# A change to a kernel

A Trainium2 kernel in raw Bass. Each change is traced through the code before it is run; then its result is given, and at the end why.

## The inputs

From the reference program:

~~~python
kernel_name = 'mk_macaron_d1_jaxref_r8_83ef56'
~~~

The reference program's inputs, by name, type and shape:

~~~text
L0_attn_x: float32 [8, 512, 128]
L0_attn_wq: float32 [128, 128]
L0_attn_bq: float32 [128]
L0_attn_wk: float32 [128, 128]
L0_attn_bk: float32 [128]
L0_attn_wv: float32 [128, 128]
L0_attn_bv: float32 [128]
L0_attn_wo: float32 [128, 128]
L0_attn_bo: float32 [128]
L0_attn_gamma: float32 [128]
L0_attn_beta: float32 [128]
L0_ffn_router_w: float32 [64, 128]
L0_ffn_w_gate: float32 [64, 128, 96]
L0_ffn_w_up: float32 [64, 128, 96]
L0_ffn_w_down: float32 [64, 96, 128]
L0_ffn_ws_gate_up: float32 [128, 192]
L0_ffn_ws_down: float32 [96, 128]
~~~

## The kernel

This version passes the check below. Parts that the changes do not touch are left out, as marked.

~~~python
from contextlib import ExitStack
import concourse.bass as bass
from concourse import mybir
F32 = mybir.dt.float32
BF16 = mybir.dt.bfloat16
U32 = mybir.dt.uint32
ALU = mybir.AluOpType
ACT = mybir.ActivationFunctionType
X = mybir.AxisListType.X
P = 128
def macaron_kernel(nc, x_in, wq, bq, wk, bk, wv, bv, wo, bo, gamma, beta,
                   router_w, w_gate, w_up, w_down, ws_gate_up, ws_down, out):
    B, S, D = x_in.shape
    T = B * S
    NT = T // P
    E, _, F = w_gate.shape
    K8, C = 8, 64
    NP2 = E // 2
    GT = 4
    NG = NT // GT
    NACC = 4
    ACC = T + C
    XW = D + E
    H, HD = 16, 8
    HS = S // H
    NH = P // HS
    NPART = 3
    NR = NPART * NPART * HD
    MR = P - 2
    SCALE = float(HD) ** -0.5
    LN_EPS = 1e-5
    NBUF = 4
    NPB = 8
    AW = 19072
    assert 2 * NACC == NPB and NH * HS == P and C * 2 == P and T % (P * GT) == 0
    x_rows = x_in.rearrange("b s d -> (b s) d")
    out_rows = out.rearrange("b s d -> (b s) d")
    xw_dram = [nc.dram_tensor(f"dispatch_rows{p}", [T, XW], F32, kind="Internal").ap() for p in range(2)]
    parts_dram = nc.dram_tensor("qk_parts", [4, 2 * NPART, P, P], BF16, kind="Internal").ap()
    ctx_dram = nc.dram_tensor("ctx", [4, P, 512], F32, kind="Internal").ap()
    acc_dram = [nc.dram_tensor(f"routed_sums{p}", [NACC * ACC, D], F32, kind="Internal").ap() for p in range(2)]
    with ExitStack() as ctx:
        def sb(name, shape, dt=F32):
            return ctx.enter_context(nc.sbuf_tensor(name, shape, dt))
        def sem(name):
            return ctx.enter_context(nc.semaphore(name))
        def wait(eng, s, value):
            if isinstance(s, Event):
                s, value = s.sem, value + s.base
            if isinstance(value, int) and value <= 0:
                return
            eng.wait_ge(s, value)
        def wait_each(eng, *waits):
            ready, taken = [], []
            for s, value in waits:
                if isinstance(s, Event):
                    s, value = s.sem, value + s.base
                if not isinstance(value, int):
                    count = eng.alloc_register()
                    eng.reg_mov(count, value)
                    taken.append(count)
                    value = count
                elif value <= 0:
                    continue
                ready.append((s, value))
            for s, value in ready:
                eng.wait_ge(s, value)
            for count in taken:
                eng.free_register(count)
        def wait_apart(eng, *waits):
            wait_each(eng, (s_cst, 1), *waits)
        x_sb = sb("x_sb", [P, NT, D])
        z_sb = sb("z_sb", [P, NT * D])
        xT_all = z_sb[:]
        wg_sb = sb("wg_sb", [P, E, F])
        wu_sb = sb("wu_sb", [P, E, F])
        wd_sb = sb("wd_sb", [F, E, D])
        wsgu_sb = sb("wsgu_sb", [P, 2 * F])
        wsd_sb = sb("wsd_sb", [F, D])
        rw_sb = sb("rw_sb", [E, D])
        rwT = sb("rwT", [P, E])
        ident = sb("ident", [P, P])
        identb = sb("identb", [P, P], BF16)
        zeros = sb("zeros", [P, 10 * D])
        keyt = sb("keyt", [P, NT])
        slot_c = sb("slot_c", [P, 1])
        acc_off = sb("acc_off", [P, NP2])
        stats = sb("stats", [P, NT, 6])
        mv = sb("mv", [P, NT, 2])
        rstd = sb("rstd", [P, NT])
        xn_sb = sb("xn_sb", [P, 2, GT, D])
        arena = sb("arena", [P, AW])
        used = [0]
        def carve(words, start=None):
            if start is not None:
                used[0] = start
            a = used[0]
            used[0] += words
            assert used[0] <= AW, used[0]
            return arena[:, a:a + words]
        xT_r = [carve(GT * P) for _ in range(2)]
        d_r = [carve(GT * E) for _ in range(2)]
        e_r = [carve(GT * E) for _ in range(2)]
        top_r = [carve(GT * K8) for _ in range(2)]
        w_r = [carve(GT * E) for _ in range(2)]
        m_r = [carve(GT) for _ in range(2)]
        den_r = [carve(GT) for _ in range(2)]
        key = carve(NT * E)
        KT = carve(NT * E)
        cand = carve(C)
        merged = carve(2 * C)
        slots = carve(C)
        kc = carve(NP2)
        tokf = carve(NP2)
        emp = carve(NP2)
        gidx = carve(NP2).bitcast(U32)
        sidx = carve(NP2).bitcast(U32)
        NGB = 16
        gat = [carve(XW) for _ in range(NGB)]
        gT = [carve(2 * P) for _ in range(2)]
        sil = [carve(4 * C) for _ in range(2)]
        hid = [carve(4 * C) for _ in range(2)]
        NYB = 4
        y_r = [carve(D) for _ in range(NYB)]
        shh = [carve(GT * P) for _ in range(2)]
        QC = H * P
        q_st = [carve(QC // 2, 0 if i == 0 else None).bitcast(BF16) for i in range(NBUF)]
        k_st = [carve(QC // 2).bitcast(BF16) for i in range(NBUF)]
        p_r = [carve(H * HS) for _ in range(NPB)]
        v_all = carve(NBUF * NH * 4 * 32)
        v_r = [v_all[:, i * NH * 128:(i + 1) * NH * 128].rearrange("p (g k c) -> p g k c", g=NH, k=4) for i in range(NBUF)]
        acc_r = p_r
        shs = [xT_r[0], xT_r[1]]
        shu = [acc_r[0], acc_r[1]]
        shy = [acc_r[2], acc_r[3]]
        xn_r = [carve(P) for _ in range(2)]
        xTt_r = [carve(P) for _ in range(2)]
        qk_r = [carve(2 * P) for _ in range(2)]
        res_r = [carve(2 * P) for _ in range(2)]
        part_r = [carve(3 * P).bitcast(BF16) for _ in range(2)]
        ctx_r = [carve(H * HS) for _ in range(2)]
        num_r = [carve(P) for _ in range(2)]
        den2_r = [carve(P) for _ in range(2)]
        cT_r = [carve(P) for _ in range(2)]
        mx_r = [carve(NH * 4) for _ in range(2)]
        mhl_r = [carve(NH * 4).bitcast(BF16) for _ in range(2)]
        mT_r = [carve(2 * P).bitcast(BF16)[0:8, :] for _ in range(2)]
        def heads(stack, rows, g):
            return stack[rows, :].rearrange("r (c g) -> r c g", g=NH)[:, :, g]
        wqk_raw = sb("wqk_raw", [P, 2 * D])
        wqk_sb = sb("wqk_sb", [P, 2 * D])
        wv_sb = sb("wv_sb", [P, D])
        wo_sb = sb("wo_sb", [P, D])
        bqk_sb = sb("bqk_sb", [P, 2])
        bv_sb = sb("bv_sb", [P, 32])
        bo_sb = sb("bo_sb", [P, D])
        gamma_sb = sb("gamma_sb", [P, D])
        beta_sb = sb("beta_sb", [P, D])
        statz = sb("statz", [P, NT, 6])
        mvz = sb("mvz", [P, NT, 2])
        rstdz = sb("rstdz", [P, NT])
        negm = sb("negm", [P, NT])
        psum = ctx.enter_context(nc.psum_tensor("psum", [P, 8 * 512], F32))
        bank = [psum[:, i * 512:(i + 1) * 512] for i in range(8)]
        s_x = [sem(f"x_loaded{c}") for c in range(4)]
        s_wr = sem("router_loaded")
        s_wsh = sem("shared_loaded")
        s_wexp = sem("experts_loaded")
        s_cst = sem("constants_ready")
        s_cst1 = sem("constants_step")
        s_zero = sem("zeros_ready")
        s_rwp = sem("router_transposed")
        s_rws = sem("router_copied")
        s_acc0 = [sem(f"sums_zeroed{p}") for p in range(2)]
        s_out = sem("out_stored")
        totals = dict(stats_done=NT, var_ready=NT, eps_added=1, std_ready=1, rstd_ready=1,
                      xn_ready=NG, xT_in_psum=NG, xT_copied=2 * NG, logits_in_psum=NG, row_max=NG, shifted_logits=NT,
                      top8_found=NT, top8_marked=NT, keys_ready=NG, exp_ready=NG, masked_exp=NG, exp_sum=NG,
                      exp_recip=NG, weights_ready=NG, keys_transposed=4, keys_copied=4, list_step=38,
                      slots_transposed=1, indices_ready=1, shared_up_in_psum=NG, shared_up_copied=NG, shared_silu=NG, shared_hidden=NG,
                      shared_out_in_psum=NG, shared_out_copied=NG, shared_added=NG, x_centered=NG, slotsT_in_psum=NP2 // 2, slotsT_copied=NP2 // 2,
                      gate_up_in_psum=NP2 // 2, silu_ready=NP2 // 2, hidden_ready=NP2 // 2, y_in_psum=NP2 // 2,
                      y_weighted=2 * NP2, sums_step=2 * NG, sums_paired=NG, sums_added=NG)
        for i in range(2):
            totals[f"xn_stored{i}"] = totals[f"weights_stored{i}"] = 16 * NG // 2
            totals[f"scattered{i}"] = 16 * NP2 // 2
            totals[f"sums_loaded{i}"] = 16 * NACC * NG // 2
        for i in range(NGB):
            totals[f"gathered{i}"] = 16 * NP2 // NGB
        ffn_sems = {name: sem(name) for name in totals}
        class Event:
            def __init__(self, name, p):
                self.sem, self.base = ffn_sems[name], p * totals[name]
        class Ffn:
            def __init__(self, p):
                n = lambda s: Event(s, p)
                self.p = p
                self.stat, self.aggr, self.sd, self.rs = n("stats_done"), n("var_ready"), n("std_ready"), n("rstd_ready")
                self.ve = n("eps_added")
                self.xn, self.xtp, self.xts = n("xn_ready"), n("xT_in_psum"), n("xT_copied")
                self.lg, self.mx, self.d = n("logits_in_psum"), n("row_max"), n("shifted_logits")
                self.top, self.rep, self.key = n("top8_found"), n("top8_marked"), n("keys_ready")
                self.ex, self.es, self.den = n("exp_ready"), n("masked_exp"), n("exp_sum")
                self.rden, self.w = n("exp_recip"), n("weights_ready")
                self.cen = n("x_centered")
                self.xns = [n(f"xn_stored{i}") for i in range(2)]
                self.ws = [n(f"weights_stored{i}") for i in range(2)]
                self.ktp, self.kts = n("keys_transposed"), n("keys_copied")
                self.rnd = n("list_step")
                self.slp = n("slots_transposed")
                self.idx = n("indices_ready")
                self.shp, self.shs, self.shh = n("shared_up_in_psum"), n("shared_silu"), n("shared_hidden")
                self.shc = n("shared_up_copied")
                self.sho, self.shy, self.shx = n("shared_out_in_psum"), n("shared_out_copied"), n("shared_added")
                self.gat = [n(f"gathered{i}") for i in range(NGB)]
                self.gtp, self.gts = n("slotsT_in_psum"), n("slotsT_copied")
                self.gu, self.sil, self.hid = n("gate_up_in_psum"), n("silu_ready"), n("hidden_ready")
                self.y, self.ys = n("y_in_psum"), n("y_weighted")
                self.sca = [n(f"scattered{i}") for i in range(2)]
                self.accl = [n(f"sums_loaded{i}") for i in range(2)]
                self.pair = n("sums_paired")
                self.add, self.acca = n("sums_step"), n("sums_added")
        ffns = [Ffn(0), Ffn(1)]
        s_watt = sem("att_weights_loaded")
        s_wqk = sem("wqk_permuted")
        s_vini = sem("v_ring_filled")
        s_kini = sem("k_stacks_filled")
        s_vst = sem("v_ring_step")
        a_xc = sem("a_x_centered")
        a_stat, a_aggr, a_ve, a_sd, a_rs = sem("a_stats"), sem("a_var"), sem("a_eps"), sem("a_std"), sem("a_rstd")
        a_xn = sem("a_xn_ready")
        a_zb = sem("a_residual_ready")
        a_xb = sem("a_x_plus_beta")
        a_use = sem("a_misc_written")
# ... lines 235 to 255 left out
        def use(kind, t):
            if isinstance(t, int):
                return where[kind, t]
            return 5 * t + (where[kind, 10] - 50)
        def lap(n, r, ring, per):
            return n * (per // ring) + (per - r * (per // ring))
        block = ctx.enter_context(nc.Block())
        @block.sync
        def _(sp):
            for c in range(4):
                part = slice(c * NT // 4, (c + 1) * NT // 4)
                sp.dma_start(x_sb[:, part, :], x_rows.rearrange("(i p) d -> p i d", p=P)[:, part, :]).then_inc(s_x[c], 16)
            sp.dma_start(rw_sb[:], router_w).then_inc(s_wr, 16)
            sp.dma_start(wsgu_sb[:], ws_gate_up).then_inc(s_wsh, 16)
            sp.dma_start(wsd_sb[:], ws_down).then_inc(s_wsh, 16)
            sp.wait_ge(s_zero, 1)
            def zero_sums(p, part=0, parts=1):
                z = acc_dram[p].rearrange("(c p r) d -> c p (r d)", p=P, r=10)
                for c in range(part, z.shape[0], parts):
                    sp.dma_start(z[c], zeros[:]).then_inc(s_acc0[p], 16)
            sp.dma_start(wv_sb[:], wv).then_inc(s_watt, 16)
            sp.dma_start(wo_sb[:], wo.rearrange("(j d) n -> d j n", d=HD)).then_inc(s_watt, 16)
            for i, (w, b) in enumerate(((wq, bq), (wk, bk))):
                sp.dma_start(wqk_raw[:, i * D:(i + 1) * D], w).then_inc(s_watt, 16)
                sp.dma_start(bqk_sb[:, i:i + 1], b.rearrange("(j d o) -> d j o", d=HD, o=1), allow_slow_non_contiguous=True).then_inc(s_watt, 16)
            for jj in range(4):
                sp.dma_start(bv_sb[jj * 32:(jj + 1) * 32, :].rearrange("p (k d) -> p k d", k=4),
                             bv.rearrange("(o k jj d) -> jj o k d", o=1, k=4, jj=4)[jj].to_broadcast([32, 4, HD]))\
                  .then_inc(s_watt, 16)
            for t, b in ((bo_sb, bo), (gamma_sb, gamma), (beta_sb, beta)):
                sp.dma_start(t[:], b.rearrange("(o c) -> o c", o=1).to_broadcast([P, D])).then_inc(s_watt, 16)
            zero_sums(0, 0, 3)
            def ffn(f):
                rows = xw_dram[f.p].rearrange("(i p) c -> p i c", p=P)
                def store(g, r):
                    wait(sp, f.xn, g + 1)
                    sp.dma_start(rows[:, bass.ds(g * GT, GT), 0:D], xn_sb[:, r, :, :]).then_inc(f.xns[r].sem, 16)
                def store_w(g, r):
                    wait(sp, f.w, g + 1)
                    sp.dma_start(rows[:, bass.ds(g * GT, GT), D:XW], w_r[r].rearrange("p (i e) -> p i e", i=GT))\
                      .then_inc(f.ws[r].sem, 16)
                store(0, 0)
                store(1, 1)
                store_w(0, 0)
                if f.p == 0:
                    zero_sums(0, 1, 3)
                with sp.Fori(1, NG // 2) as i:
                    for r in range(2):
                        store(2 * i + r, r)
                        store_w(2 * i + (r - 1), 1 - r)
                store_w(NG - 1, 1)
                if f.p == 0:
                    zero_sums(0, 2, 3)
                    for w, t in ((w_gate, wg_sb), (w_up, wu_sb), (w_down, wd_sb)):
                        sp.dma_start(t[:], w.rearrange("e k n -> k e n")).then_inc(s_wexp, 16)
                wait(sp, f.shx, NG)
                wait(sp, f.sca[0], 16 * (NP2 // 2))
                wait(sp, f.sca[1], 16 * (NP2 // 2))
                accs = acc_dram[f.p].rearrange("(a t) d -> a t d", a=NACC)[:, 0:T, :].rearrange("a (i p) d -> a p i d", p=P)
                def load(g, r):
                    wait(sp, f.acca, g - 1)
                    for a in range(NACC):
                        sp.dma_start(acc_r[r * NACC + a].rearrange("p (i d) -> p i d", i=GT),
                                     accs[a, :, bass.ds(g * GT, GT), :]).then_inc(f.accl[r].sem, 16)
                def store_out(g):
                    wait(sp, f.acca, g + 1)
                    sp.dma_start(out_rows.rearrange("(i p) d -> p i d", p=P)[:, bass.ds(g * GT, GT), :],
                                 x_sb[:, bass.ds(g * GT, GT), :]).then_inc(s_out, 16)
                load(0, 0)
                load(1, 1)
                with sp.Fori(1, NG // 2) as i:
                    for r in range(2):
                        load(2 * i + r, r)
                        if f.p == 1:
                            store_out(2 * i + (r - 2))
                if f.p == 1:
                    store_out(NG - 2)
                    store_out(NG - 1)
                    sp.wait_ge(s_out, 16 * NG)
            def attention():
                def max_rows(t, r):
                    sp.wait_ge(a_read, use("m", t) + 1)
                    sp.dma_start(q_st[r][MR:P, :].rearrange("h (q c) -> h q c", q=4), mT_r[r % 2])\
                      .then_inc(a_mrow[r], 16)
                def stack_store(t, r):
                    sp.wait_ge(a_parts, t + 1)
                    sp.dma_start(parts_dram[r].rearrange("c p t -> p c t"),
                                 part_r[r % 2].rearrange("p (c t) -> p c t", t=P)).then_inc(a_pst, 16)
                def stack_load(t, r):
                    wait_each(sp, (a_ST, 16 * (t - 3)), (a_pst, 16 * t + 16))
                    parts = parts_dram[r].rearrange("c p t -> c (p t)")
                    for a in range(NPART):
                        rows = slice(a * NPART * HD, (a + 1) * NPART * HD)
                        sp.dma_start(q_st[r][rows, :], parts[a:a + 1].to_broadcast([NPART, P * P])).then_inc(a_stk[r], 16)
                    sp.dma_start(k_st[r][0:NR, :], parts[NPART:2 * NPART].rearrange("(o c) x -> o (c x)", o=1)
                                 .to_broadcast([NPART, NPART * P * P])).then_inc(a_stk[r], 16)
                def ctx_store(t, r):
                    sp.wait_ge(a_cx, t + 1)
                    sp.dma_start(ctx_dram[r], ctx_r[r % 2]).then_inc(a_cst, 16)
                def ctx_load(t, r):
                    wait_each(sp, (a_use, use("o", t - 2) + 1 if not isinstance(t, int) or t >= 2 else 0),
                              (a_cst, 16 * t + 16))
                    for k, dst in enumerate((num_r, den2_r)):
                        src = ctx_dram[r].rearrange("(g x) c -> g (x c)", g=NH)[:, k * HD * 512:(k + 1) * HD * 512]
                        sp.dma_start(dst[r % 2].rearrange("p (g s) -> p g s", g=NH),
                                     src.rearrange("g (p s) -> p g s", s=HS)).then_inc(a_cd[r % 2], 16)
                sp.wait_ge(s_vini, 2)
                sp.wait_ge(s_kini, 1)
                for t in range(3):
                    stack_store(t, t)
                    stack_load(t, t)
                stack_store(3, 3)
                max_rows(0, 0)
                def step(n, r, end=NT):
                    mid = not isinstance(n, int)
                    if mid or n + 3 < end:
                        stack_load(n + 3, (r + 3) % NBUF)
                    if mid or n + 1 < end:
                        max_rows(n + 1, (r + 1) % NBUF)
                    if mid or n >= 1:
                        ctx_store(n - 1, (r - 1) % NBUF)
                    if mid or n + 4 < end:
                        stack_store(n + 4, r)
                    if mid or n >= 1:
                        ctx_load(n - 1, (r - 1) % NBUF)
                for n in range(NBUF):
                    step(n, n)
                    zero_sums(1, n, NBUF)
                with sp.Fori(1, NT // NBUF - 1) as i:
                    for r in range(NBUF):
                        step(NBUF * i + r, r)
                for n in range(NT - NBUF, NT):
                    step(n, n % NBUF)
                ctx_store(NT - 1, (NT - 1) % NBUF)
                ctx_load(NT - 1, (NT - 1) % NBUF)
            ffn(ffns[0])
            attention()
            ffn(ffns[1])
        @block.gpsimd
        def _(pool):
            pool.memset(zeros[:], 0.0).then_inc(s_zero, 1)
            pool.memset(ident[:], 0.0).then_inc(s_cst1, 1)
            pool.memset(identb[:], 0.0).then_inc(s_cst1, 1)
            pool.wait_ge(s_cst1, 2)
            for t in (ident, identb):
                pool.affine_select(out=t[:], in_=t[:], compare_op=ALU.not_equal, fill=1.0, base=0,
                                   pattern=[[-1, P]], channel_multiplier=1).then_inc(s_cst, 1)
            f32 = dict(allow_small_or_imprecise_dtypes=True)
            pool.iota(keyt[:], pattern=[[-P, NT]], base=T, channel_multiplier=-1, **f32).then_inc(s_cst, 1)
            for half in range(2):
                rows = slice(half * C, (half + 1) * C)
                pool.wait_ge(s_cst, 3 + 2 * half)
                pool.iota(slot_c[rows, :], pattern=[[0, 1]], base=0, channel_multiplier=1, **f32).then_inc(s_cst, 1)
                pool.iota(acc_off[rows, :], pattern=[[0, NP2 // 2], [2 * ACC, 2]], base=half * ACC,
                          channel_multiplier=0, **f32).then_inc(s_cst, 1)
            def ffn(f):
                def normalise(g, r):
                    xn = xn_sb[:, r, :, :]
                    wait(pool, f.xns[r], 16 * ((g - r) // 2) if isinstance(g, int) else 8 * (g - r))
                    wait(pool, f.xtp, g - 1)
                    pool.tensor_tensor(xn, x_sb[:, bass.ds(g * GT, GT), :],
                                       mv[:, bass.ds(g * GT, GT), 0:1].to_broadcast([P, GT, D]),
                                       ALU.subtract).then_inc(f.cen.sem, 1)
                    wait(pool, f.cen, g + 1)
                    pool.tensor_tensor(xn, xn, rstd[:, bass.ds(g * GT, GT)].unsqueeze(2).to_broadcast([P, GT, D]),
                                       ALU.mult).then_inc(f.xn.sem, 1)
                pool.wait_ge(s_cst, 7)
                wait(pool, f.rs, 1)
                normalise(0, 0)
                normalise(1, 1)
                with pool.Fori(1, NG // 2) as i:
                    for r in range(2):
                        normalise(2 * i + r, r)
                def shared_mul(g, r):
                    wait(pool, f.shx, g - 1)
                    wait(pool, f.shs, g + 1)
                    wait(pool, f.shc, g + 1)
                    wait(pool, f.sho, g - 1)
                    pool.tensor_tensor(shh[r][0:F, :], shs[r][0:F, :], shu[r][0:F, :], ALU.mult).then_inc(f.shh.sem, 1)
                def shared_add(g, r):
                    wait(pool, f.shh, g + 2 if not isinstance(g, int) or g + 2 < NG else NG)
                    wait(pool, f.shy, g + 1)
                    xs = x_sb[:, bass.ds(g * GT, GT), :]
                    pool.tensor_tensor(xs, xs, shy[r].rearrange("p (i d) -> p i d", i=GT), ALU.add).then_inc(f.shx.sem, 1)
                shared_mul(0, 0)
                shared_mul(1, 1)
                shared_add(0, 0)
                with pool.Fori(1, NG // 2) as i:
                    for r in range(2):
                        shared_mul(2 * i + r, r)
                        shared_add(2 * i + (r - 1), 1 - r)
                shared_add(NG - 1, 1)
                wait(pool, f.shx, NG)
                wait(pool, f.idx, 1)
                for r in range(2):
                    wait(pool, f.xns[r], 16 * (NG // 2))
                    wait(pool, f.ws[r], 16 * (NG // 2))
                pool.wait_ge(s_acc0[f.p], 16 * (NACC * ACC // (P * 10)))
                def gather(k):
                    wait(pool, f.ys, 4 * ((k - NGB) // 2 + 1) if k >= NGB else 0)
                    pool.indirect_dma_start(out=gat[k % NGB], out_offset=None, in_=xw_dram[f.p],
                                            in_offset=bass.IndirectOffsetOnAxis(ap=gidx[:, k:k + 1], axis=0),
                                            ).then_inc(f.gat[k % NGB].sem, 16)
                LEAD = 12
                for k in range(LEAD):
                    gather(k)
                for k in range(NP2):
                    if k + LEAD < NP2:
                        gather(k + LEAD)
                    wait(pool, f.ys, 4 * (k // 2) + 2 * (k % 2) + 2)
                    wait(pool, f.sca[k % 2], 16 * (k // 2))
                    pool.indirect_dma_start(out=acc_dram[f.p], in_=y_r[k % NYB], in_offset=None,
                                            out_offset=bass.IndirectOffsetOnAxis(ap=sidx[:, k:k + 1], axis=0),
                                            compute_op=ALU.add).then_inc(f.sca[k % 2].sem, 16)
                def pair(g, r):
                    wait(pool, f.accl[r], 16 * NACC * ((g - r) // 2 + 1) if isinstance(g, int)
                                 else 8 * NACC * (g - r) + 16 * NACC)
                    a, b = acc_r[r * NACC + NACC - 2], acc_r[r * NACC + NACC - 1]
                    pool.tensor_tensor(a, a, b, ALU.add).then_inc(f.pair.sem, 1)
                if f.p == 1:
                    with pool.Fori(0, NG // 2) as i:
# ... lines 477 to 487 left out
            def clear_stacks():
                wait(pool, ffns[0].ys, 2 * NP2)
                for i in range(NBUF):
                    ins = pool.memset(q_st[i][:, :], 0.0)
                ins.then_inc(s_vini, 1)
                pool.memset(v_all, 0.0).then_inc(s_vst, 1)
                pool.wait_ge(s_vst, 1)
                pool.memset(v_all.rearrange("p (a c) -> p a c", c=32)[:, :, HD:2 * HD], 1.0).then_inc(s_vini, 1)
                pool.wait_ge(s_vini, 2)
            def center(t, r):
                xt = x_sb[:, bass.ds(t, 1), :].rearrange("p a d -> p (a d)")
                wait(pool, a_rs, 1 if isinstance(t, int) else 0)
                wait(pool, a_use, use("x", t - 2) + 1 if not isinstance(t, int) or t >= 2 else 0)
                pool.tensor_tensor(xn_r[r % 2], xt, mv[:, bass.ds(t, 1), 0].to_broadcast([P, D]), ALU.subtract)\
                    .then_inc(a_xc, 1)
                pool.wait_ge(a_xc, t + 1)
                pool.tensor_tensor(xn_r[r % 2], xn_r[r % 2], rstd[:, bass.ds(t, 1)].to_broadcast([P, D]), ALU.mult)\
                    .then_inc(a_xn, 1)
                pool.wait_ge(a_xn, t + 1)
                pool.tensor_tensor(z_sb[:, bass.ds(t * P, P)], xn_r[r % 2], bo_sb[:], ALU.add).then_inc(a_zb, 1)
                pool.tensor_tensor(xt, xt, beta_sb[:], ALU.add).then_inc(a_xb, 1)
            def split(t, r):
                p1, p2, p3 = [part_r[r % 2].rearrange("p (qk c t) -> p c qk t", qk=2, c=3)[:, c] for c in range(3)]
# ... lines 511 to 523 left out
                def prep(t, r):
                    center(t, r)
                    split(t, r)
# ... lines 527 to 541 left out
        def _(dve):
            def variance(first, last, stat, aggr, ve):
                inc = lambda ins, s: ins.then_inc(s.sem if isinstance(s, Event) else s, 1)
                for i in range(first, last):
                    wait(dve, stat, i + 1)
                    inc(dve.bn_aggr(mv[:, i, :], stats[:, i, :]), aggr)
                wait(dve, aggr, last)
                inc(dve.tensor_scalar(rstd[:, first:last], mv[:, first:last, 1], LN_EPS, None, ALU.add), ve)
            def inverse_std(first, last, count, sd, rs):
                wait(dve, sd, count)
                dve.reciprocal(rstd[:, first:last], rstd[:, first:last])\
                   .then_inc(rs.sem if isinstance(rs, Event) else rs, 1)
                wait(dve, rs, count)
            def v_copy(t, r):
                dve.wait_ge(a_use, use("v", t) + 1)
                wait(dve, a_PV, 4 * (t - 3))
                b = bv_sb[:].rearrange("p (k c) -> p k c", k=4).unsqueeze(1).to_broadcast([P, NH, 4, HD])
                dve.tensor_tensor(v_r[r][:, :, :, 0:HD], bank[7][:, 0:P].rearrange("p (g k c) -> p g k c", g=NH, k=4),
                                  b, ALU.add).then_inc(a_read, 1)
            def ffn(f):
                variance(0, NT, f.stat, f.aggr, f.ve)
                inverse_std(0, NT, 1, f.sd, f.rs)
                def route(g, r):
# ... lines 565 to 570 left out
                    dve.tensor_reduce(m_r[r], lg, X, ALU.max).then_inc(f.mx.sem, 1)
                    wait(dve, f.mx, g + 1)
                    for j in range(GT):
                        dve.tensor_scalar(d[:, j, :], lg[:, j, :], m_r[r][:, j:j + 1], -88.0,
                                          ALU.subtract, ALU.max).then_inc(f.d.sem, 1)
                    for j in range(GT):
                        wait_apart(dve, (f.d, g * GT + j + 1))
                        dve.max(top[:, j, :], d[:, j, :]).then_inc(f.top.sem, 1)
                    for j in range(GT):
                        wait_apart(dve, (f.top, g * GT + j + 1), (f.ex, g + 1))
                        dve.match_replace(d[:, j, :], top[:, j, :], d[:, j, :], 1.0).then_inc(f.rep.sem, 1)
                    wait(dve, f.rep, GT * (g + 1))
                    dve.scalar_tensor_tensor(out=kk[:, bass.ds(g * GT, GT), :], in0=d, scalar=0.5,
                                             in1=keyt[:, bass.ds(g * GT, GT)].unsqueeze(2).to_broadcast([P, GT, E]),
                                             op0=ALU.is_gt, op1=ALU.mult).then_inc(f.key.sem, 1)
                    dve.scalar_tensor_tensor(out=e_r[r], in0=d_r[r], scalar=0.5, in1=e_r[r],
                                             op0=ALU.is_gt, op1=ALU.mult).then_inc(f.es.sem, 1)
                    wait(dve, f.es, g + 1)
                    dve.tensor_reduce(den_r[r], e, X, ALU.add).then_inc(f.den.sem, 1)
                    wait(dve, f.den, g + 1)
                    dve.reciprocal(den_r[r], den_r[r]).then_inc(f.rden.sem, 1)
                    wait(dve, f.rden, g + 1)
                    wait(dve, f.ws[r], 16 * ((g - r) // 2) if isinstance(g, int) else 8 * (g - r))
                    dve.scalar_tensor_tensor(out=w_r[r].rearrange("p (j e) -> p j e", j=GT), in0=e, scalar=0.5,
                                             in1=den_r[r].unsqueeze(2).to_broadcast([P, GT, E]),
                                             op0=ALU.mult, op1=ALU.mult).then_inc(f.w.sem, 1)
                dve.wait_ge(s_cst, 7)
                route(0, 0)
                route(1, 1)
                with dve.Fori(1, NG // 2) as i:
                    for r in range(2):
                        route(2 * i + r, r)
                step = [0]
                def link(ins):
                    step[0] += 1
                    ins.then_inc(f.rnd.sem, 1)
                    wait(dve, f.rnd, step[0])
                def top_list(dst, src):
                    for c in range(0, C, 8):
                        link(dve.max(dst[:, c:c + 8], src))
                        if c + 8 < C:
                            link(dve.match_replace(src, dst[:, c:c + 8], src, 0.0))
                wait(dve, f.kts, 4)
                top_list(cand, KT)
                link(dve.tensor_copy(merged[0:E, 0:C], cand[0:E, :]))
                link(dve.tensor_copy(merged[0:E, C:2 * C], cand[E:2 * E, :]))
                top_list(slots[0:E, :], merged[0:E, :])
                wait(dve, f.slp, 1)
                both = bank[6][0:C, 0:E].rearrange("c (k two) -> c k two", two=2)
                link(dve.tensor_copy(kc[0:C, :], both[:, :, 0]))
                link(dve.tensor_copy(kc[C:P, :], both[:, :, 1]))
                link(dve.tensor_scalar(tokf, kc, -1.0, float(T), ALU.mult, ALU.add))
                link(dve.tensor_scalar(gidx, tokf, float(T - 1), None, ALU.min))
                link(dve.tensor_scalar(emp, kc, 0.0, slot_c[:, 0:1], ALU.is_equal, ALU.mult))
                link(dve.tensor_tensor(emp, emp, acc_off[:], ALU.add))
                dve.tensor_tensor(sidx, tokf, emp, ALU.add).then_inc(f.idx.sem, 1)
                def hidden(q):
                    r = q % 2
                    wait(dve, f.sil, q + 1)
                    wait(dve, f.y, q - 1)
                    dve.tensor_tensor(hid[r][0:F, :], sil[r][0:F, :], bank[2 + r][0:F, 4 * C:8 * C],
                                      ALU.mult).then_inc(f.hid.sem, 1)
                hidden(0)
                for q in range(NP2 // 2):
                    r = q % 2
                    if q + 1 < NP2 // 2:
                        hidden(q + 1)
                    wait(dve, f.y, q + 1)
                    for j in range(2):
                        k = 2 * q + j
                        wait(dve, f.sca[k % 2], 16 * ((k - NYB) // 2 + 1) if k >= NYB else 0)
                        for half in range(2):
                            rows = slice(half * C, (half + 1) * C)
                            col = D + 2 * k + half
                            dve.tensor_scalar(y_r[k % NYB][rows, :], bank[4 + r][rows, j * D:(j + 1) * D],
                                              gat[k % NGB][rows, col:col + 1], None, ALU.mult).then_inc(f.ys.sem, 1)
                def add(g, r):
                    xs = x_sb[:, bass.ds(g * GT, GT), :]
                    for a in range(NACC - 1):
                        if a == 0:
                            wait(dve, f.accl[r], 16 * NACC * ((g - r) // 2 + 1) if isinstance(g, int)
                                        else 8 * NACC * (g - r) + 16 * NACC)
                        else:
                            wait(dve, f.add, 2 * g + a)
                        if a == NACC - 2:
                            wait(dve, f.pair, g + 1)
                        src = acc_r[r * NACC + a].rearrange("p (i d) -> p i d", i=GT)
                        ins = dve.tensor_tensor(xs, xs, src, ALU.add)
                        ins.then_inc((f.add if a < NACC - 2 else f.acca).sem, 1)
                def next_stats(g):
                    wait(dve, f.acca, g + 1)
                    for j in range(GT):
                        dve.bn_stats(stats[:, bass.ds(g * GT + j, 1), :].rearrange("p a c -> p (a c)"),
                                     x_sb[:, bass.ds(g * GT + j, 1), :].rearrange("p a d -> p (a d)")).then_inc(a_stat, 1)
                if f.p == 1:
                    with dve.Fori(0, NG // 2) as i:
                        for r in range(2):
                            add(2 * i + r, r)
                    return
                for i in range(NBUF):
                    if i == 2:
                        wait(dve, f.sca[0], 16 * (NP2 // 2))
                        wait(dve, f.sca[1], 16 * (NP2 // 2))
                    ins = dve.memset(k_st[i][:, :], -1.0)
                ins.then_inc(s_kini, 1)
                dve.wait_ge(s_watt, 16 * 13)
                for i in range(2):
                    dve.tensor_copy(wqk_sb[:, i * D:(i + 1) * D].rearrange("k (d j) -> k d j", d=HD),
                                    wqk_raw[:, i * D:(i + 1) * D].rearrange("k (j d) -> k d j", d=HD)).then_inc(s_wqk, 1)
                for g in range(NG):
                    add(g, g % 2)
                    next_stats(g)
                    if g == 0:
# ... lines 684 to 690 left out
            def attention():
                variance(GT, NT, a_stat, a_aggr, a_ve)
                inverse_std(GT, NT, 2, a_sd, a_rs)
                def row_max(t, r, p):
                    dve.wait_ge(a_S, 8 * t + (p + 1))
                    src = psum[:, (p % 2) * 1024:(p % 2) * 1024 + 1024].rearrange("p (a k) -> p a k", a=2)
                    dve.tensor_reduce(mx_r[r % 2][:, 2 * p:2 * p + 2], src, X, ALU.max).then_inc(a_mx, 1)
                def max_high(t, r):
                    dve.wait_ge(a_mx, 8 * t + 8)
                    hl = mhl_r[r % 2].rearrange("p (g h q) -> p g h q", g=NH, h=2)
                    mx = mx_r[r % 2].rearrange("p (g q) -> p g q", g=NH)
                    dve.tensor_copy(hl[:, :, 0, :], mx).then_inc(a_hi, 1)
                def max_low(t, r):
                    dve.wait_ge(a_hi, t + 1)
                    hl = mhl_r[r % 2].rearrange("p (g h q) -> p g h q", g=NH, h=2)
                    mx = mx_r[r % 2].rearrange("p (g q) -> p g q", g=NH)
                    dve.tensor_tensor(hl[:, :, 1, :], mx, hl[:, :, 0, :], ALU.subtract).then_inc(a_hl, 1)
                def ctx_div(t, r):
                    dve.wait_ge(a_cd[r % 2], lap(t, r % 2, 2, 16 * 2))
                    dve.reciprocal(den2_r[r % 2], den2_r[r % 2]).then_inc(a_rc, 1)
                    dve.wait_ge(a_rc, t + 1)
                    wait(dve, a_use, use("o", t - 2) + 1 if not isinstance(t, int) or t >= 2 else 0)
                    dve.tensor_tensor(cT_r[r % 2], num_r[r % 2], den2_r[r % 2], ALU.mult).then_inc(a_ct, 1)
                def z_add(t):
                    dve.wait_ge(a_use, use("o", t) + 1)
                    dve.wait_ge(a_zb, t + 1)
                    z = z_sb[:, bass.ds(t * P, P)]
                    dve.tensor_tensor(z, bank[7][:, 0:P], z, ALU.add).then_inc(a_read, 1)
                def z_stats(t):
                    dve.wait_ge(a_read, use("o", t) + 1)
                    dve.bn_stats(statz[:, bass.ds(t, 1), :].rearrange("p a c -> p (a c)"),
                                 z_sb[:, bass.ds(t * P, P)]).then_inc(a_zs, 1)
# ... lines 723 to 761 left out
                dve.wait_ge(a_za, NT)
                dve.tensor_scalar(rstdz[:], mvz[:, :, 1], LN_EPS, None, ALU.add).then_inc(a_zve, 1)
                dve.wait_ge(a_zsd, 1)
                dve.reciprocal(rstdz[:], rstdz[:]).then_inc(a_zrs, 1)
# ... lines 766 to 769 left out
                for g in range(NG):
                    z = z_sb[:, g * GT * P:(g + 1) * GT * P].rearrange("p (i d) -> p i d", i=GT)
                    xs = x_sb[:, g * GT:(g + 1) * GT, :]
                    dve.wait_ge(a_fin1, g + 1)
                    dve.tensor_tensor(xs, xs, z, ALU.add).then_inc(a_fin, 1)
                    dve.wait_ge(a_fin, g + 1)
                    for t in range(g * GT, (g + 1) * GT):
# ... lines 777 to 787 left out
        def _(act):
            def ffn(f):
                wait(act, f.ve, 1)
                act.activation(rstd[:], rstd[:], ACT.Sqrt).then_inc(f.sd.sem, 1)
                def route(g, r):
                    wait(act, f.xtp, g + 1)
                    wait(act, f.lg, g - 1)
                    act.activation(xT_r[r], bank[r][:], ACT.Copy).then_inc(f.xts.sem, 1)
                    act.activation(xT_all[:, bass.ds(g * (GT * P), GT * P)], bank[r][:], ACT.Copy).then_inc(f.xts.sem, 1)
                    wait(act, f.d, GT * (g + 1))
                    wait(act, f.w, g - 1)
                    act.activation(e_r[r], d_r[r], ACT.Exp).then_inc(f.ex.sem, 1)
                route(0, 0)
                route(1, 1)
                with act.Fori(1, NG // 2) as i:
                    for r in range(2):
                        route(2 * i + r, r)
                for b in range(4):
                    wait(act, f.ktp, b + 1)
                    act.activation(KT[:, b * 512:(b + 1) * 512], bank[4 + b][:], ACT.Copy).then_inc(f.kts.sem, 1)
                def shared_up(g, r):
                    wait(act, f.shp, g + 1)
                    wait(act, f.shh, g - 1)
                    act.activation(shs[r][0:F, :], bank[r][0:F, :], ACT.Silu).then_inc(f.shs.sem, 1)
                    act.activation(shu[r][0:F, :], bank[2 + r][0:F, :], ACT.Copy).then_inc(f.shc.sem, 1)
                def shared_out(g, r):
                    wait(act, f.sho, g + 1)
                    wait(act, f.shx, g - 1)
                    act.activation(shy[r], bank[4 + r][:], ACT.Copy, scale=0.5).then_inc(f.shy.sem, 1)
                shared_up(0, 0)
                shared_up(1, 1)
                shared_out(0, 0)
                with act.Fori(1, NG // 2) as i:
                    for r in range(2):
                        shared_up(2 * i + r, r)
                        shared_out(2 * i + (r - 1), 1 - r)
                shared_out(NG - 1, 1)
                for q in range(NP2 // 2):
                    r = q % 2
                    wait(act, f.gtp, q + 1)
                    wait(act, f.gu, q - 1)
                    act.activation(gT[r], bank[r][:, 0:2 * P], ACT.Copy).then_inc(f.gts.sem, 1)
                    wait(act, f.gu, q + 1)
                    wait(act, f.hid, q - 1)
                    act.activation(sil[r][0:F, :], bank[2 + r][0:F, 0:4 * C], ACT.Silu).then_inc(f.sil.sem, 1)
            def attention():
                def std(first, last, count):
                    act.wait_ge(a_ve, count)
                    act.activation(rstd[:, first:last], rstd[:, first:last], ACT.Sqrt).then_inc(a_sd, 1)
                std(0, GT, 1)
                def xT_copy(t, r):
                    act.wait_ge(a_use, use("x", t) + 1)
                    act.activation(xTt_r[r % 2], bank[7][:, 0:P], ACT.Copy).then_inc(a_read, 1)
                def qk_copy(t, r):
                    act.wait_ge(a_use, use("q", t) + 1)
                    wait(act, a_parts, t - 1)
                    for i in range(2):
                        ins = act.activation(qk_r[r % 2][:, i * P:(i + 1) * P].rearrange("p (s g) -> p g s", g=NH),
                                             bank[7][:, i * P:(i + 1) * P].rearrange("p (g s) -> p g s", g=NH),
                                             ACT.Identity, bias=bqk_sb[:, i:i + 1])
                    ins.then_inc(a_read, 1)
                def max_copy(t, r):
                    act.wait_ge(a_use, use("m", t) + 1)
                    if not isinstance(t, int) or t >= 2:
                        act.wait_ge(a_mrow[(r - 2) % NBUF], lap(t - 2, (r - 2) % NBUF, NBUF, 16))
                    act.activation(mT_r[r % 2].rearrange("m (c g) -> m g c", g=NH),
                                   bank[7][0:8, 0:2 * P].bitcast(BF16).rearrange("m (g c) -> m g c", g=NH),
                                   ACT.Copy).then_inc(a_read, 1)
                def ctx_copy(t, r):
                    act.wait_ge(a_PV, 4 * t + 4)
                    if not isinstance(t, int) or t >= 2:
                        act.wait_ge(a_cd[r % 2], lap(t - 2, r % 2, 2, 16 * 2))
                    act.activation(ctx_r[r % 2], bank[6][:, :], ACT.Copy).then_inc(a_cx, 1)
# ... lines 861 to 900 left out
        def _(pe):
            def ffn(f):
                def route(g, r):
                    wait(pe, f.xn, g + 1)
                    wait(pe, f.xts, 2 * (g - 1))
                    for j in range(GT):
                        ins = pe.transpose(bank[r][:, j * P:(j + 1) * P], xn_sb[:, r, j, :], ident[:])
                    ins.then_inc(f.xtp.sem, 1)
                    wait(pe, f.xts, 2 * g + 1)
                    wait(pe, f.d, GT * (g - 1))
                    for j in range(GT):
                        ins = pe.matmul(bank[2 + r][:, j * E:(j + 1) * E], xT_r[r][:, j * P:(j + 1) * P], rwT[:],
                                        start=True, stop=True)
                    ins.then_inc(f.lg.sem, 1)
# ... lines 915 to 926 left out
                def up(g, r):
                    wait(pe, f.shc, g - 1)
                    pe.matmul(bank[r][0:F, :], wsgu_sb[:, 0:F], xT_all[:, bass.ds(g * (GT * P), GT * P)],
                              start=True, stop=True)
                    pe.matmul(bank[2 + r][0:F, :], wsgu_sb[:, F:2 * F], xT_all[:, bass.ds(g * (GT * P), GT * P)],
                              start=True, stop=True).then_inc(f.shp.sem, 1)
                def down(g, r):
                    wait(pe, f.shh, g + 1)
                    wait(pe, f.shy, g - 1)
                    for j in range(GT):
                        ins = pe.matmul(bank[4 + r][:, j * D:(j + 1) * D], shh[r][0:F, j * P:(j + 1) * P], wsd_sb[:],
                                        start=True, stop=True)
                    ins.then_inc(f.sho.sem, 1)
# ... lines 940 to 953 left out
                def slots_t(q):
                    r = q % 2
                    wait(pe, f.gts, q - 1)
                    for j in range(2):
                        k = 2 * q + j
                        wait(pe, f.gat[k % NGB], 16 * (k // NGB + 1))
                        ins = pe.transpose(bank[r][:, j * P:(j + 1) * P], gat[k % NGB][:, 0:D], ident[:])
                    ins.then_inc(f.gtp.sem, 1)
                def down_e(q):
# ... lines 963 to 965 left out
                    for j in range(2):
                        for half in range(2):
                            e = 4 * q + 2 * j + half
                            rows = slice(half * C, (half + 1) * C)
                            ins = pe.matmul(bank[4 + r][rows, j * D:(j + 1) * D],
                                            hid[r][0:F, (2 * j + half) * C:(2 * j + half + 1) * C], wd_sb[:, e, :],
                                            start=True, stop=True)
# ... lines 973 to 975 left out
                slots_t(0)
                for q in range(NP2 // 2):
                    r = q % 2
                    wait(pe, f.gts, q + 1)
# ... lines 980 to 984 left out
                    ins.then_inc(f.gu.sem, 1)
                    if q + 1 < NP2 // 2:
                        slots_t(q + 1)
                    if q:
                        down_e(q - 1)
                down_e(NP2 // 2 - 1)
            pe.wait_ge(s_cst, 2)
            pe.wait_ge(s_wr, 16)
            pe.transpose(bank[0][:, 0:E], rw_sb[:], ident[0:E, 0:E]).then_inc(s_rwp, 1)
            pe.wait_ge(s_rws, 1)
            def attention():
                def misc(kind, t):
                    i = use(kind, t)
                    wait(pe, a_read, i)
                def xT(t, r):
                    pe.wait_ge(a_xn, t + 1)
                    misc("x", t)
                    pe.transpose(bank[7][:, 0:P], xn_r[r % 2], ident[:]).then_inc(a_use, 1)
                def qk(t, r):
                    misc("q", t)
                    for i in range(2):
                        ins = pe.matmul(bank[7][:, i * P:(i + 1) * P], wqk_sb[:, i * D:(i + 1) * D], xTt_r[r % 2],
                                        start=True, stop=True)
                    ins.then_inc(a_use, 1)
                def v(t, r):
                    misc("v", t)
                    for g in range(NH):
                        for jj in range(4):
                            ins = pe.matmul(bank[7][jj * 32:(jj + 1) * 32, g * 32:(g + 1) * 32],
                                            xTt_r[r % 2][:, g * HS:(g + 1) * HS],
                                            wv_sb[:].rearrange("e (k jj d) -> e jj k d", k=4, jj=4)[:, jj, :, :],
                                            start=True, stop=True, tile_position=(0, jj * 32))
                    ins.then_inc(a_use, 1)
                def maxT(t, r):
                    pe.wait_ge(a_hl, t + 1)
                    misc("m", t)
                    for g in range(NH):
                        ins = pe.transpose(bank[7][0:8, g * P // 2:(g + 1) * P // 2].bitcast(BF16),
                                           mhl_r[r % 2][:, 8 * g:8 * g + 8], identb[:])
                    ins.then_inc(a_use, 1)
                def proj(t, r):
                    pe.wait_ge(a_ct, t + 1)
                    misc("o", t)
                    pe.matmul(bank[7][:, 0:D], cT_r[r % 2], wo_sb[:], start=True, stop=True).then_inc(a_use, 1)
                def scores(t, r, tau):
                    g, qt = tau // 4, tau % 4
                    if tau == 0:
                        pe.wait_ge(a_stk[r], lap(t, r, NBUF, 16 * (NPART + 1)))
                    if tau % 2 == 0:
                        wait(pe, a_mx, 8 * t + (tau // 2 - 1))
                    rows = slice(0, MR)
                    ins = pe.matmul(bank[tau % 4][:, :], heads(q_st[r], rows, g)[:, qt * P:(qt + 1) * P],
                                    heads(k_st[r], rows, g), start=True, stop=True)
                    if tau % 2:
                        ins.then_inc(a_S, 1)
                def scores_t(t, r, tau):
                    kt, g = tau // 4, tau % 4
                    if tau == 0:
                        pe.wait_ge(a_mrow[r], lap(t, r, NBUF, 16))
                    wait(pe, a_P, 16 * t + (tau - 1))
                    rows = slice(0, P)
                    keys = heads(k_st[r], rows, g)[:, kt * P:(kt + 1) * P]
                    pe.matmul(bank[4 + tau % 2][:, :], keys, heads(q_st[r], rows, g), start=True, stop=True)\
                      .then_inc(a_ST, 1)
                def pv(t, r, kt):
                    pe.wait_ge(a_P, 16 * t + (4 * kt + 4))
                    if kt == 0:
                        wait(pe, a_cx, t)
                        pe.wait_ge(a_read, use("v", t) + 1)
                    for g in range(NH):
                        ins = pe.matmul(bank[6][32 * g:32 * g + 32, :], v_r[r][:, g, kt, :], p_r[(4 * kt + g) % NPB],
                                        start=(kt == 0), stop=(kt == 3), tile_position=(0, 32 * g))
                    ins.then_inc(a_PV, 1)
# ... lines 1058 to 1078 left out
                pe.wait_ge(s_wqk, 2)
                wait(pe, ffns[0].ys, 2 * NP2)
                def prep(t):
                    xT(t, t)
                    qk(t, t)
                    if t < 3:
                        v(t, t)
# ... lines 1086 to 1107 left out
_INS = ["L0_attn_x", "L0_attn_wq", "L0_attn_bq", "L0_attn_wk", "L0_attn_bk", "L0_attn_wv", "L0_attn_bv", "L0_attn_wo",
        "L0_attn_bo", "L0_attn_gamma", "L0_attn_beta", "L0_ffn_router_w", "L0_ffn_w_gate", "L0_ffn_w_up",
        "L0_ffn_w_down", "L0_ffn_ws_gate_up", "L0_ffn_ws_down"]
def kernel(**inputs):
# ... lines 1112 to 1116 left out
    for name in _INS:
        a = np.ascontiguousarray(inputs[name])
        arrays[f"in_{name}"] = a
        args.append(nc.dram_tensor(f"in_{name}", a.shape, mybir.dt.from_np(a.dtype), kind="ExternalInput").ap())
    out = nc.dram_tensor("out_x", inputs["L0_attn_x"].shape, F32, kind="ExternalOutput").ap()
# ... lines 1122 to 1125 left out
~~~

## The check

Each version is built for the chip and then run in the instruction-level simulator with its race detector on. The run must end, and the outputs must be finite and agree with the reference within bounds. A version can fail by a data race, a semaphore race, a deadlock, NaN or inf, wrong values, a read of memory that it has not written, or a refusal by the build. The simulator fills memory that was never written with NaN and refuses most reads of bytes that still belong to an earlier tile.

## Change 1, to the kernel above

~~~diff
--- before.py
+++ after.py
@@ -85,6 +85,9 @@
         keyt = sb("keyt", [P, NT])
         slot_c = sb("slot_c", [P, 1])
         acc_off = sb("acc_off", [P, NP2])
+        row_p = sb("row_p", [P, NP2], U32)
+        row_i = sb("row_i", [P, NP2], U32)
+        rowf = sb("rowf", [P, NP2])
         stats = sb("stats", [P, NT, 6])
         mv = sb("mv", [P, NT, 2])
         rstd = sb("rstd", [P, NT])
@@ -176,7 +179,7 @@
         totals = dict(stats_done=NT, var_ready=NT, eps_added=1, std_ready=1, rstd_ready=1,
                       xn_ready=NG, xT_in_psum=NG, xT_copied=2 * NG, logits_in_psum=NG, row_max=NG, shifted_logits=NT,
                       top8_found=NT, top8_marked=NT, keys_ready=NG, exp_ready=NG, masked_exp=NG, exp_sum=NG,
-                      exp_recip=NG, weights_ready=NG, keys_transposed=4, keys_copied=4, list_step=38,
+                      exp_recip=NG, weights_ready=NG, keys_transposed=4, keys_copied=4, list_step=41,
                       slots_transposed=1, indices_ready=1, shared_up_in_psum=NG, shared_up_copied=NG, shared_silu=NG, shared_hidden=NG,
                       shared_out_in_psum=NG, shared_out_copied=NG, shared_added=NG, x_centered=NG, slotsT_in_psum=NP2 // 2, slotsT_copied=NP2 // 2,
                       gate_up_in_psum=NP2 // 2, silu_ready=NP2 // 2, hidden_ready=NP2 // 2, y_in_psum=NP2 // 2,
@@ -311,7 +314,7 @@
                 wait(sp, f.shx, NG)
                 wait(sp, f.sca[0], 16 * (NP2 // 2))
                 wait(sp, f.sca[1], 16 * (NP2 // 2))
-                accs = acc_dram[f.p].rearrange("(a t) d -> a t d", a=NACC)[:, 0:T, :].rearrange("a (i p) d -> a p i d", p=P)
+                accs = acc_dram[f.p].rearrange("(a t) d -> a t d", a=NACC)[:, 0:T, :].rearrange("a (p i) d -> a p i d", p=P)
                 def load(g, r):
                     wait(sp, f.acca, g - 1)
                     for a in range(NACC):
@@ -405,7 +408,7 @@
             for half in range(2):
                 rows = slice(half * C, (half + 1) * C)
                 pool.wait_ge(s_cst, 3 + 2 * half)
-                pool.iota(slot_c[rows, :], pattern=[[0, 1]], base=0, channel_multiplier=1, **f32).then_inc(s_cst, 1)
+                pool.iota(slot_c[rows, :], pattern=[[0, 1]], base=1, channel_multiplier=1, **f32).then_inc(s_cst, 1)
                 pool.iota(acc_off[rows, :], pattern=[[0, NP2 // 2], [2 * ACC, 2]], base=half * ACC,
                           channel_multiplier=0, **f32).then_inc(s_cst, 1)
             def ffn(f):
@@ -623,7 +626,10 @@
                 link(dve.tensor_scalar(gidx, tokf, float(T - 1), None, ALU.min))
                 link(dve.tensor_scalar(emp, kc, 0.0, slot_c[:, 0:1], ALU.is_equal, ALU.mult))
                 link(dve.tensor_tensor(emp, emp, acc_off[:], ALU.add))
-                dve.tensor_tensor(sidx, tokf, emp, ALU.add).then_inc(f.idx.sem, 1)
+                link(dve.tensor_scalar(row_p[:], gidx, P - 1, NT.bit_length() - 1, ALU.bitwise_and, ALU.logical_shift_left))
+                link(dve.tensor_scalar(row_i[:], gidx, P.bit_length() - 1, None, ALU.logical_shift_right))
+                link(dve.tensor_tensor(rowf[:], row_p[:], row_i[:], ALU.add))
+                dve.tensor_tensor(sidx, rowf[:], emp, ALU.add).then_inc(f.idx.sem, 1)
                 def hidden(q):
                     r = q % 2
                     wait(dve, f.sil, q + 1)
~~~

### Trace

1. The hunks in order.
 - New SBUF tensors `row_p`, `row_i` (U32) and `rowf` (F32), each `[P, NP2]`.
 - `list_step` goes from 38 to 41, which moves the base of the second pass's `f.rnd`.
 - In `ffn` on the sync queue, the read view of `acc_dram` changes from `(i p)` to `(p i)`.
 - `slot_c` gets `base=1` instead of 0.
 - Vector adds three linked instructions: and/shift left into `row_p`, shift right into `row_i`, and add into `rowf`. The `sidx` add now reads `rowf` instead of `tokf`.

2. Sizes come first. `KT` is carved with `NT * E` words and filled by four copies of 512 columns, so `NT * E` = 2048. `cand` holds two halves on the partitions, `cand[0:E, :]` and `cand[E:2 * E, :]`, and `kc[0:C]` reads `bank[6][0:C, 0:E]`. With E = 64, NT = 32 and T = 4096. The zeroing check agrees: ACC = 4160, NACC*ACC = 16640, and 16640/1280 = 13 whole chunks. `x_sb` holds D = 128 columns per token block. NT = 32 is a power of two, so `NT.bit_length() - 1` is 5, and `P.bit_length() - 1` is 7.

3. Space, because the arena is large. F = 128 would put the three expert weights at 98304 bytes; with arena, x and z that is 207360, and `zeros` and `xn_sb` would then take it over the roughly 208 KiB that the Trainium skill's SBUF page calls usable. The passing kernel therefore implies a smaller F. With F = 96: experts 81920, x and z 32768, arena 76288, the tensors from `wsgu_sb` to `xn_sb` about 13500, attention weights and statistics about 6000. The sum is about 210500 bytes. The growth is 3*32*4 = 384 bytes, giving about 210900 of about 212,800. It fits.

4. Does the new total match the increments? `top_list` issues 8 max and 7 match_replace, 15 links. Twice that is 30, plus two `merged` copies gives 32. Then come two `kc` copies, `tokf`, `gidx`, and two for `emp`: 38. Three more make 41. The last add increments `f.idx`, not `f.rnd`. In pass 0 the waits run 1 to 41. In pass 1 the base is 41, so waits run 42 to 82. Each `link` waits for its own step, so the counter cannot run ahead. The constant is right.

5. What does the key hold? `keyt` is `T - P*i - p`, so `tokf = T - kc` is the token i*128 + p. An empty slot has `kc` = 0, `tokf` = 4096, and `gidx` = min(4096, 4095) = 4095. `gidx` is a U32 view written from an fp32 result, so it holds true integers, and its link wait at step 36 precedes the bit instructions.

6. The new row: `(gidx & 127) << 5` is p*32, `gidx >> 7` is i, and `rowf` is p*32 + i.
 - Token 0: 0.
 - Token 1: p=1, i=0, row 32.
 - Token 2000: p=80, i=15, row 2575.
 - Token 4095: p=127, i=31, row 4064+31 = 4095.
 The map is a bijection on 0 to 4095, so distinct tokens keep distinct rows within a scatter.

7. Do empty slots still avoid real rows? `rowf` for an empty slot is 4095, since it comes from the clamped `gidx`. `emp` multiplies `is_equal` by `slot_c`, now 1 to 64 in each half, because `channel_multiplier=1` counts within the `rows` slice. The row becomes 4096 to 4159, plus `acc_off`. ACC is 4160, so the last is inside its own section, and each empty slot in a half has its own row. With the old base of 0, slot 0 would have hit row 4095; `base=1` is what closes that. A filled slot multiplies by zero, so it is unaffected.

8. Does the reader agree? `accs` slices `0:T` of each section, then splits as `a (p i) d`, so row p*32+i goes to partition p, block i. `x_sb` loads with `(i p)`, so its partition p, block i is token i*128+p. For group g=0 on partition 1, rows 32 to 35 hold tokens 1, 129, 257, 385, which are the tokens in `x_sb[1, 0:4]`. The middle group g=4 reads i=16 to 19; the last, g=7, reads 28 to 31. They match in both passes, as `accs` is built inside `ffn(f)`. Each partition reads one contiguous 2 KiB run.

9. Could another user of the old numbering remain? The gather uses `gidx` into `xw_dram`, whose store stays `(i p)`, and `gidx` itself is not altered. Zeroing covers all rows whatever their order. The scatter takes only `sidx`. In the printed lines nobody else reads `acc_dram`. The output store from `x_sb` stays `(i p)`.

10. Are the operands legal and exact? The bitwise ops take U32 in and U32 out, and both ops of the first are bit operations with integer immediates 127 and 5. The Trainium skill's DVE operand page says bit-vector mode passes raw bits and takes an immediate as a raw pattern, so these are exact if the integers are encoded as integers, which their Python type suggests. The `rowf` add converts U32 to fp32; values below 4096 are well under 2^24. The final sum, at most 3*4160+4159 = 16639, is exact too. All operands start at partition 0, so the two-input adds have no quadrant mismatch.

11. Ordering: `row_p` and `row_i` are written before `rowf` reads them, with `link` waits after each. `rowf` is waited for before `sidx`. Pool reads `gidx` and `sidx` only after `wait(pool, f.idx, 1)`, which follows everything on Vector. In pass 1, `rowf` is rewritten; the pass 0 read finished before `f.idx`, on which gathers, scatters, `accl` and Vector's own `add` depend. Scatter to load order is still held by the two `f.sca` waits of `16 * (NP2 // 2)`, and scatters still wait for their parity's predecessor. `slot_c` is covered by `dve.wait_ge(s_cst, 7)`.

12. Weighing up: producer, dump rows and reader all move together, and the semaphore total follows. The riskiest access is the permuted read of `acc_dram`, closed by `rowf` = p*NT+i feeding `sidx`. What is left is the builder's treatment of the integer immediates. The forecast is a pass.

Verdict before the run: it passes the check (chance of passing: 91 in 100).

### Result

The version passed the check. It also gave the right result on a Trainium2 chip.

## Why change 1 passed

A near version failed with a data race:

~~~text
RaceCondition: Single-core race (core 0)
WRITE(arena) without proper synchronization with prior op READ(arena) that updates scattered1 to 256, but this WRITE only waited on scattered1 >= 240. The prior op is SDMA packets on SWDGE queue 0 (qPoolDynamic) engines 0,1,2,3,4,5,6,7,8,9,10,11,12,13,14,15 (#63 on engine 0).
Prior Instruction I-1137 :  PL DMACopy out=[dt.float32@routed_sums0_set:[[128, 16640], [1, 128]]] in=[dt.float32@arena_set+12240:[[19072, 128], [1, 128]], dt.uint32@arena_set+7151:[[19072, 128], [1, 1]], R[Pool_last_index_1135]] queue=qPoolDynamic mode=Copy oob_is_err=True cce_op=AluOpType.add single_packet=False ant_dge_precooked=False  update:S[scattered1]+=16
[cut]
~~~

From that version to this one:

~~~diff
--- before.py
+++ after.py
@@ -86,4 +86,7 @@
         slot_c = sb("slot_c", [P, 1])
         acc_off = sb("acc_off", [P, NP2])
+        row_p = sb("row_p", [P, NP2], U32)
+        row_i = sb("row_i", [P, NP2], U32)
+        rowf = sb("rowf", [P, NP2])
         stats = sb("stats", [P, NT, 6])
         mv = sb("mv", [P, NT, 2])
@@ -116,7 +119,4 @@
         gidx = carve(NP2).bitcast(U32)
         sidx = carve(NP2).bitcast(U32)
-        row_p = carve(NP2).bitcast(U32)
-        row_i = carve(NP2).bitcast(U32)
-        rowf = carve(NP2)
         NGB = 16
         gat = [carve(XW) for _ in range(NGB)]
@@ -627,8 +627,8 @@
                 link(dve.tensor_scalar(emp, kc, 0.0, slot_c[:, 0:1], ALU.is_equal, ALU.mult))
                 link(dve.tensor_tensor(emp, emp, acc_off[:], ALU.add))
-                link(dve.tensor_scalar(row_p, gidx, P - 1, NT.bit_length() - 1, ALU.bitwise_and, ALU.logical_shift_left))
-                link(dve.tensor_scalar(row_i, gidx, P.bit_length() - 1, None, ALU.logical_shift_right))
-                link(dve.tensor_tensor(rowf, row_p, row_i, ALU.add))
-                dve.tensor_tensor(sidx, rowf, emp, ALU.add).then_inc(f.idx.sem, 1)
+                link(dve.tensor_scalar(row_p[:], gidx, P - 1, NT.bit_length() - 1, ALU.bitwise_and, ALU.logical_shift_left))
+                link(dve.tensor_scalar(row_i[:], gidx, P.bit_length() - 1, None, ALU.logical_shift_right))
+                link(dve.tensor_tensor(rowf[:], row_p[:], row_i[:], ALU.add))
+                dve.tensor_tensor(sidx, rowf[:], emp, ALU.add).then_inc(f.idx.sem, 1)
                 def hidden(q):
                     r = q % 2
~~~

The place where it could most easily have broken is the arena layout, which attention carves again from word 0. Recounting with T=4096, D=128, E=64: `sidx` ends at word 7152, `gat` takes 3072 words, `gT`, `sil` and `hid` 512 each, so `y_r[3]` occupies 12144 to 12271. Attention's `v_all` starts at 8192 + 8*512 = 12288. `y_r[3]` thus lies inside `p_r[7]`, refilled as `acc_r` only after `wait(sp, f.sca[1], 16 * (NP2 // 2))`, that is 256.

The near version carved three 32-word buffers after `sidx`. That pushed `y_r[3]` to 12240 to 12367, 80 words into `v_all`. The message agrees: the scatter reads `arena_set+12240`, with its index at 7151, column 31 of `sidx`. The WRITE's instruction is cut; it is likely `pool.memset(v_all, 0.0)`. `clear_stacks` waits for `ffns[0].ys`, not for the last scatter, and Pool's last scatter wait is 16*15 = 240. `sb("row_p", ...)` and its two companions leave the carved offsets unchanged.

The rule comes from the code and the message: compute may not overwrite the source of an unfinished DMA until a wait or an explicit drain shows that DMA finished.

The trace in hindsight. The forecast was right, but its steps never recounted the arena overlay, where the near version broke. Steps 6 to 8 decided the value question: writer and reader use the same row p*32+i, and empty slots avoid real rows. Step 3 adds up total space only; it does not ask which attention buffer covers `y_r`.

Step 9 is false in "nobody else reads `acc_dram`": the scatter with `compute_op=ALU.add` reads its destination too. Scatters of one parity are kept in order by the `f.sca` waits, and the two parities and the two halves add into separate sections of ACC = 4160 rows.

The result settles step 10's doubt: the build accepts the integer immediates, and the values are right in the simulator and, separately, on the chip.

To carry over. When scratch buffers are added to a kernel whose arena is carved twice, recompute the offset of every later buffer and check which second-phase buffer now overlaps it, and whether that writer waits for the last DMA reading it.
